# A change to a kernel

A Trainium2 kernel in raw Bass. Each change is traced through the code before it is run; then its result is given, and at the end why.

## The inputs

From the reference program:

~~~python
kernel_name = 'mk_gnn_resnorm_d4_gnn_r8_13d711'
~~~

The reference program's inputs, by name, type and shape:

~~~text
x: float32 [6250, 256]
src: int32 [106250]
dst: int32 [106250]
edge_weight: float32 [106250]
L0_gnn_W6: float32 [256, 256]
L0_gnn_b6: float32 [256]
L0_gnn_W7: float32 [256, 256]
L0_gnn_b7: float32 [256]
L0_gnn_Wp: float32 [256, 256]
L0_gnn_bp: float32 [256]
L1_gnn_w1: float32 [256, 128]
L1_gnn_b1: float32 [128]
L1_gnn_w2: float32 [128, 256]
L1_gnn_b2: float32 [256]
L1_gnn_gcn_w: float32 [256, 1]
L1_gnn_gcn_b: float32 [1]
L2_gnn_W1: float32 [256, 512]
L2_gnn_b1: float32 [256]
L2_gnn_W2: float32 [256, 256]
L2_gnn_b2: float32 [256]
L2_gnn_w_ih: float32 [768, 256]
L2_gnn_w_hh: float32 [768, 256]
L2_gnn_b_ih: float32 [768]
L2_gnn_b_hh: float32 [768]
L2_gnn_gamma: float32 [256]
L2_gnn_beta: float32 [256]
L3_gnn_W_f: float32 [128, 256]
L3_gnn_W_b: float32 [128, 256]
L3_gnn_bias_param: float32 [256]
~~~

## The kernel

This version passes the check below. Parts that the changes do not touch are left out, as marked.

~~~python
from contextlib import ExitStack
import concourse.bass as bass
from concourse import mybir
ALU = mybir.AluOpType
ACT = mybir.ActivationFunctionType
AX_X = mybir.AxisListType.X
F32 = mybir.dt.float32
BF16 = mybir.dt.bfloat16
F16 = mybir.dt.float16
I32 = mybir.dt.int32
I16 = mybir.dt.int16
ds = bass.ds
P = 128
D = 256
GROUP = 4
RING = 8
SPAN = 24
# ... lines 18 to 43 left out
def countdown(engine, t, pairs):
    return (pairs - 1 - t) * 2 if isinstance(t, int) else engine.snap(t * -2 + (pairs - 1) * 2, min_val=0, max_val=2 * (pairs - 1))
def in_range(t, turns):
    return not isinstance(t, int) or 0 <= t < turns
class Chain:
    def __init__(self, engine, sem):
        self.engine, self.sem, self.count, self.start = engine, sem, 0, None
# ... lines 51 to 56 left out
        self.before, self.per_turn = self.count, per_turn
# ... lines 58 to 61 left out
def build(nc, A, out):
# ... lines 63 to 93 left out
    wt_dram = nc.dram_tensor("weights_transposed", [2, P, 2560], F32).ap()
    h6_dram = nc.dram_tensor("h6_table", [NBE * P, D], F32).ap()
    q_dram = nc.dram_tensor("q_table", [NBE * P, D], F32).ap()
    x2t_dram = nc.dram_tensor("x2_turned", [NBE * P // 2, 2 * D], F32).ap()
# ... lines 98 to 102 left out
    with ctx:
# ... lines 104 to 112 left out
        big = sb("big", [P, 3 * NBE * D // 2])
# ... lines 114 to 132 left out
        wc = spare(0, 1536).rearrange("p (k n) -> p k n", k=2)
        whh = spare(1536, 1536).rearrange("p (k n) -> p k n", k=2)
        gamma_bc, beta_bc = (spare(3072 + D * k, D) for k in range(2))
        x2t_k, xn_k = ([spare(a + 512 * k, 512) for k in range(2)] for a in (3584, 4608))
# ... lines 137 to 219 left out
        gru_rows = wbuf[0:6, 4 * D:6 * D].bitcast(BF16)
        gru_bias, rest_rows, hidden_bias = (ring[0:rows, LATER + a:LATER + a + n] for rows, a, n in ((6, 0, 4 * D), (6, 4 * D, 2 * D), (3, 6 * D, 2 * D)))
# ... lines 222 to 231 left out
        before = sb("before", [P, P])
# ... lines 233 to 263 left out
        x2_rest gru_rows values_ready slot_val slot_cp slot_prod slot_acc slot_eq slot_sel slot_w_ready pool_chain h_sum l0_ready staged one_hot mm accd d_staged
        d_t d_at d_m d_h d_m2 d_h7 d_res x_in wb_in consts_in col_ready col_done gate_step
        gate_done spa_in spa_out pass_ready p_split l2_oh l2_t l2_cp l2_p l2_add l2_silu
        l2_c l2_acc sqrt_in sqrt_out x2_done x2_mul x2_stat x2_agg x2_std x2_inv x2_out sp_waited p_diff p_high p_mid g_agg g_t1 g_a1 g_ab g_rz g_n
        g_tanh g_xn g_ms1 g_std1 g_ms2 g_std2 g_done gru_in x2t_in x2t_out x3_done x_bias f_out f_bias y_sum y_stat y_agg y_std y_inv y_out w5_in y_ready""".split()
        S = {n: sem(n) for n in names}
# ... lines 270 to 285 left out
        for name, (a, rows, width) in NAT.items():
            for r in range(rows if name != "W2" else 0):
# ... lines 288 to 295 left out
        def _(sp):
# ... lines 297 to 307 left out
            for name, (a, rows, width) in NAT.items():
                sp.dma_start(w_nat[:, a:a + rows * width].rearrange("p (r n) -> p r n", r=rows),
# ... lines 310 to 324 left out
            for k in range(2):
                for lo, hi in ((0, 512), (768, 2560)):
                    sp.dma_start(wt_dram[k, :, lo:hi], w_tr[:, k, lo:hi]).then_inc(S["wt_stored"], 16)
# ... lines 328 to 346 left out
                    load_rows(i, v, (2, 2, 5, 3, 3)[v])
            load_rows(LONG_TURNS, 0, 2)
            def store_h6(i, q):
                sp.wait_ge(S["d_h"], i * 2 + q + 1 + 2)
                sp.dma_start(dense_rows(h6_dram, i * 2 + q), hq[:, q, :]).then_inc(pair["h_out"][q], 16)
            with sp.Fori(0, PAIRS) as i:
                for q in range(2):
                    store_h6(i, q)
            sp.wait_ge(S["d_m"], NBE + 2)
            sp.dma_start(wbuf[:, 0:512].rearrange("p (k n) -> p k n", k=2), A["L0_gnn_W7"].rearrange("(k p) n -> p k n", p=P)).then_inc(S["wb_in"], 16)
            sp.dma_start(wbuf[:, 512:1024].rearrange("p (k n) -> p k n", k=2), A["L0_gnn_Wp"].rearrange("(k p) n -> p k n", p=P)).then_inc(S["wb_in"], 16)
            sp.wait_ge(S["places"], 1)
            sp.dma_start(x_sb[:, 0:NB - 1, :], A["x"][0:(NB - 1) * P, :].rearrange("(b p) f -> p b f", p=P)).then_inc(S["x_in"], 16)
            sp.dma_start(x_sb[0:LAST, NB - 1, :], A["x"][(NB - 1) * P:N, :]).then_inc(S["x_in"], 16)
            for q in range(2):
                sp.wait_ge(pair["h_out"][q], BASE["h_out"] + 16 * PAIRS)
            sp.dma_start(hq[:, 0, :], A["L0_gnn_bp"].partition_broadcast(P)).then_inc(S["x_in"], 16)
            sp.wait_ge(S["d_m2"], NBE + 2)
            sp.dma_start(wbuf[:, 0:256].rearrange("p (k n) -> p k n", k=2), A["L1_gnn_w1"].rearrange("(k p) n -> p k n", p=P)).then_inc(S["wb_in"], 16)
            sp.dma_start(wbuf[:, 256:512], A["L1_gnn_w2"]).then_inc(S["wb_in"], 16)
            sp.dma_start(bias_rows[0:1, 0:D], A["L1_gnn_b2"].rearrange("(a n) -> a n", a=1)).then_inc(S["wb_in"], 16)
            sp.wait_ge(S["slot_w_ready"], 2)
            sp.dma_start(loc_dram.rearrange("(g p n) -> p g n", p=P, n=P), slot_w.rearrange("p (g n) -> p g n", n=P)).then_inc(S["locs_out"], 16)
            sp.wait_ge(S["d_staged"], 2 * NBE)
            sp.wait_ge(S["locs_out"], 32)
            def load_slots(b, k, first):
                if not first:
                    sp.wait_ge(S["slot_sel"], b - 2)
                sp.dma_start(slot_rows[:, k, :], loc_dram[ds(b * EDGES, EDGES)].partition_broadcast(P)).then_inc(rows_in[k], 16)
            for b in range(5):
                load_slots(b, b % 3, b < 3)
            with sp.Fori(1, BATCHES // 3) as i:
                for k in range(3):
                    load_slots(i * 3 + 2 + k, (2 + k) % 3, False)
            sp.wait_ge(S["gate_done"], 1)
            sp.wait_ge(S["wt_stored"], 80)
            sp.dma_start(wbuf[:, 0:1024].rearrange("p (k n) -> p k n", k=2), wt_dram[:, :, 0:512].rearrange("k p n -> p k n")).then_inc(S["wb_in"], 16)
            def store_x2(i, k, n):
                sp.wait_ge(S["x2_done"], i + 1)
                apart(sp, S["sp_waited"])
                if not (isinstance(i, int) and i == 0):
                    sp.wait_ge(S["x2_out"], i * 16)
                apart(sp, S["sp_waited"])
                sp.dma_start(x2_dram[ds(n * P, 2 * P), :].rearrange("(q p) f -> p q f", p=P),
                             x2_buf[k].rearrange("p (q f) -> p q f", q=2)).then_inc(S["x2_out"], 16)
            def store_q(i, n):
                for q in range(2):
                    sp.wait_ge(S["d_h"], i * 2 + 4 + NBE)
                    apart(sp, S["sp_waited"])
                    sp.dma_start(dense_rows(q_dram, n + q), hq[:, q, :]).then_inc(pair["tab_out"][q], 16)
            def store_turn(t, par):
                n = countdown(sp, t, PAIRS)
                if in_range(t, PAIRS):
                    store_x2(t, par, n)
                if in_range(t - 2, PAIRS):
                    sp.wait_ge(S["d_at"], t * 2 + 2 * NBE)
                    apart(sp, S["sp_waited"])
                    if not (isinstance(t, int) and t == 2):
                        sp.wait_ge(S["x2t_out"], t * 16 - 32)
                    apart(sp, S["sp_waited"])
                    sp.dma_start(x2t_dram[ds((n + 4) * (P // 2), P), :], turned[:, par, :]).then_inc(S["x2t_out"], 16)
                if in_range(t - 4, PAIRS):
                    store_q(t - 4, n + 8)
            staggered(sp, PAIRS, 4, store_turn)
            sp.wait_ge(S["x2_out"], 16 * PAIRS)
            sp.wait_ge(S["x2t_out"], 16 * PAIRS)
            for q in range(2):
                sp.wait_ge(pair["tab_out"][q], BASE["tab_out"] + 16 * PAIRS)
            sp.wait_ge(S["gru_rows"], 1)
            sp.dma_start(gru_bias[0:3, 0:3 * D], A["L2_gnn_b_ih"].partition_broadcast(3)).then_inc(S["gru_in"], 16)
            sp.dma_start(gru_bias[0:3, 3 * D:4 * D], A["L2_gnn_b_hh"][2 * D:3 * D].partition_broadcast(3)).then_inc(S["gru_in"], 16)
            sp.dma_start(gru_bias[3:6, 0:3 * D], v_dram.rearrange("a n -> (a n)").partition_broadcast(3)).then_inc(S["gru_in"], 16)
# ... lines 419 to 433 stand in the diff
                    apart(sp, S["sp_waited"])
                    sp.wait_ge(S["x2t_in"], t * 16 + 32)
                    apart(sp, S["sp_waited"])
                    sp.dma_start(x2t_k[par], x2_turned(t + 2)).then_inc(S["x2t_in"], 16)
                i = t - 4
                if in_range(i, PAIRS):
                    sp.wait_ge(S["d_h"], i * 2 + 4 + 2 * NBE)
                    apart(sp, S["sp_waited"])
                    for q in range(2):
                        sp.dma_start(dense_rows(fwd_dram, i * 2 + q), hq[:, q, 0:P]).then_inc(pair["tab_out"][q], 16)
                        sp.dma_start(dense_rows(bwd_dram, i * 2 + q), hq[:, q, P:D]).then_inc(pair["tab_out"][q], 16)
            for t in range(4):
                state_turn(t, t % 2)
            with sp.Fori(0, (PAIRS - 7) // 2) as i:
                for k in range(2):
                    state_turn(i * 2 + 4 + k, k)
            for t in range(PAIRS - 3, PAIRS + 4):
                state_turn(t, t % 2)
            for q in range(2):
                sp.wait_ge(pair["tab_out"][q], BASE["tab_out"] + 48 * PAIRS)
            with sp.Fori(0, NBE) as n:
                sp.wait_ge(S["f_out"], n + 2)
                sp.dma_start(hq[:, 0, 0:P], dense_rows(fwd_dram, n)).then_inc(pair["fin_in"][0], 16)
                sp.dma_start(hq[:, 0, P:D], dense_rows(bwd_dram, n)).then_inc(pair["fin_in"][0], 16)
            with sp.Fori(0, PAIRS - 1) as i:
                sp.wait_ge(S["y_ready"], i + 1)
                sp.dma_start(out[ds(i * (2 * P), 2 * P), :].rearrange("(q p) f -> p q f", p=P), x_sb[:, ds(i * 2, 2), :]).then_inc(S["y_out"], 16)
            sp.wait_ge(S["y_ready"], PAIRS)
            sp.dma_start(out[(NB - 1) * P:N, :], x_sb[0:LAST, NB - 1, :]).then_inc(S["y_out"], 16)
            sp.wait_ge(S["y_out"], 16 * PAIRS)
        @block.gpsimd
        def _(pool):
            pool.memset(ident[:, :], 0.0).then_inc(S["consts"], 1)
            pool.memset(ones[:, :], 1.0).then_inc(S["consts"], 1)
            pool.memset(before[:, :], 1.0).then_inc(S["consts"], 1)
            pool.wait_ge(S["consts"], 3)
            pool.affine_select(out=ident[:, :], in_=ident[:, :], compare_op=ALU.not_equal, fill=1.0, base=0,
                               pattern=[[-1, P]], channel_multiplier=1).then_inc(S["consts"], 1)
            pool.affine_select(out=before[:, :], in_=before[:, :], compare_op=ALU.is_gt, fill=0.0, base=0,
                               pattern=[[1, P]], channel_multiplier=-1).then_inc(S["consts"], 1)
            pool.iota(iota_i[:, :], pattern=[[1, P]], base=0, channel_multiplier=0).then_inc(S["consts"], 1)
            pool.iota(tile_no_i[:, :], pattern=[[P, TG]], base=0, channel_multiplier=1).then_inc(S["consts"], 1)
            pool.iota(node_i[:, :], pattern=[[P, NBE]], base=0, channel_multiplier=1).then_inc(S["consts"], 1)
            pool.iota(node_no_i[:, :], pattern=[[1, 1]], base=0, channel_multiplier=1).then_inc(S["consts"], 1)
            pool.iota(blk_s[:, :], pattern=[[1, TC]], base=-1, channel_multiplier=0).then_inc(S["consts"], 1)
            pool.iota(pos_start[:, :], pattern=[[1, J]], base=0, channel_multiplier=J).then_inc(S["consts"], 1)
            def windows(rec, index, done):
                rows = rec.rearrange("(r s) w -> r (s w)", s=P)
                flat = win.rearrange("p g s w -> p g (s w)")
                for g in range(TG):
                    pool.indirect_dma_start(out=flat[:, g, :], out_offset=None, in_=rows,
                                            in_offset=bass.IndirectOffsetOnAxis(ap=index[:, g:g + 1], axis=0)).then_inc(done, 16)
            pool.wait_ge(S["flag_ready"], 1)
            unsorted = pool.value_load(flag_i[0:1, 0:1], min_val=0, max_val=E)
            with pool.If(unsorted > 0):
                pool.wait_ge(S["slow_pos"], 1)
                def scatter_slowly(j, first):
                    if not first:
                        pool.wait_ge(S["rec_d_done"], j * 16)
                    pool.tensor_copy(stage_i[:, 0, 0:1], pos_d[:, ds(j, 1)]).then_inc(S["slow_pos"], 1)
                    pool.tensor_copy(stage_r[:, 0, 0, :], pay[:, ds(j, 1), :].rearrange("p a w -> p (a w)")).then_inc(S["slow_pos"], 1)
                    pool.wait_ge(S["slow_pos"], j * 2 + 3)
                    apart(pool, S["pool_waited"])
                    pool.indirect_dma_start(out=rec_d, out_offset=bass.IndirectOffsetOnAxis(ap=stage_i[:, 0, 0:1], axis=0),
                                            in_=stage_r[:, 0, 0, :], in_offset=None).then_inc(S["rec_d_done"], 16)
                scatter_slowly(0, True)
                with pool.Fori(1, J) as j:
                    scatter_slowly(j, False)
                pool.wait_ge(S["rec_d_done"], J * 16)
            with pool.Else():
                pool.dma_start(rec_d.rearrange("(p j) w -> p (j w)", j=J), pay[:, 0:J, :].rearrange("p j w -> p (j w)")).then_inc(S["rec_d_done"], 16)
                pool.wait_ge(S["rec_d_done"], 16)
# ... lines 506 to 610 left out
        def _(pe):
            regs = [pe.alloc_register(f"pe_blk{j}") for j in range(8)]
            slot_regs = regs + [pe.alloc_register(f"pe_blk{j}") for j in range(8, BATCH)]
            pe.sem_inc(S["mm"], 8)
# ... lines 615 to 648 left out
            def out_degrees(first, last):
                with pe.Fori(first, last) as i:
                    for k in range(2):
                        pe.wait_ge(S["dego_oh"], i * 2 + k + 1)
                        for u in range(BATCH):
                            mm = pe.matmul(bank[7][:, 0:3 * NP], oh_k[k][:, u, :], prod_k[k][:, u, :], start=False, stop=False, skip_group_check=True)
# ... lines 655 to 674 left out
            pe.matmul(bank[7][:, 0:3 * NP], ones[:, :], zeros[:, 0:3 * NP], start=True, stop=False, skip_group_check=True)
# ... lines 676 to 713 left out
            def slot_sums(b, k):
                pe.wait_ge(S["slot_prod"], b + 1 + 3)
                for u in range(BATCH):
                    mm = pe.matmul(bank[7][:, 0:3 * NP], low_oh[k][:, u, :], high_val[k][:, u, :], start=False, stop=False, skip_group_check=True)
# ... lines 718 to 728 left out
            def scatter_pass(k, kk, slots, shift):
                def octet(o, v):
# ... lines 731 to 733 left out
                    for h in range(2):
                        pe.matmul(bank[(v + shift) % 3 * 2 + h][:, :].rearrange("p (b f) -> p b f", f=P), zero_row,
                                  zero_row.unsqueeze(1).to_broadcast([1, 512 // P, P]), start=True, stop=False, skip_group_check=True)
                    for u in range(RING):
# ... lines 738 to 743 left out
                        pe.matmul(sums[:, ds(b, 1), :].rearrange("p b f -> p (b f)"), oh[:, place, :], gbuf[:, u, 0:P],
                                  start=False, stop=True, skip_group_check=True).then_inc(S["mm"], 1)
# ... lines 746 to 800 left out
            for b in range(4, 8):
                pe.matmul(bank[b][:, 0:HALF], ident_b[:, :], zeros.bitcast(BF16)[:, 0:HALF], start=True, stop=False, skip_group_check=True)
            def second_pass(i, own, earlier, tiles=SPAN):
                for u in range(tiles):
# ... lines 805 to 817 left out
                    for k in range(2):
                        for h, (lo, hi) in enumerate(halves):
                            mm = pe.matmul(bank[4 + 2 * k + h][:, 0:hi - lo], low_k[2 * w + k][:, :, r:r + 1].rearrange("p n a -> p (n a)"),
                                           high_k[(u + 2 * RING) % 3][:, lo:hi], start=False, stop=False, skip_group_check=True)
# ... lines 822 to 859 left out
            pe.matmul(bank[7][:, 0:3 * NP], ones[:, :], zeros[:, 0:3 * NP], start=True, stop=False, skip_group_check=True)
# ... lines 861 to 865 left out
            pe.matmul(bank[0][0:1, 256:256 + D], ones[:, 0:1], zeros[:, :], start=True, stop=False, skip_group_check=True)
            with pe.Fori(0, NBE) as b:
                pe.wait_ge(S["col_ready"], b + 1)
                pe.matmul(bank[0][0:1, 256:256 + D], ones[:, 0:1], x_sb[:, ds(b, 1), :].rearrange("p a f -> p (a f)"),
                          start=False, stop=False, skip_group_check=True).then_inc(S["col_done"], 1)
# ... lines 871 to 875 left out
            pe.wait_ge(S["gate_step"], 2)
            for k in range(2):
                mm = pe.matmul(bank[1][:, 4:5], wbuf[:, k * P:(k + 1) * P], cols[:, 4 + k:5 + k], start=(k == 0), stop=(k == 1))
            mm.then_inc(S["pe_chain"], 1)
            pe.wait_ge(S["gate_step"], 3)
            pe.matmul(bank[1][0:1, 128:128 + D], cols[:, 6:7], wbuf[:, 256:512], start=True, stop=False)
            pe.matmul(bank[1][0:1, 128:128 + D], ones[0:1, 0:1], bias_rows[0:1, 0:D], start=False, stop=True).then_inc(S["pe_chain"], 1)
            pe.wait_ge(S["gate_step"], 4)
            pe.matmul(bank[4][:, 0:D], ones[0:1, :], staged_x[0:1, 1, :], start=True, stop=True).then_inc(S["pe_chain"], 1)
            node_sums()
            pe.wait_ge(S["wb_in"], 32 + 48 + 16)
            w_ab = wbuf[:, 0:1024].rearrange("p (k n) -> p k n", k=2)
            def d4_turn(t, par):
                i, k2 = t - 5, (par + 1) % 2
                if in_range(i, PAIRS):
                    pe.wait_ge(S["x2_done"], i + 1)
                    pe.wait_ge(S["d_at"], i * 2 + 2 * NBE)
                    for q in range(2):
                        for k in range(2):
                            mm = pe.transpose(bank[4 + k2][:, k * D + q * P:k * D + (q + 1) * P],
                                              x2_buf[k2][:, q * D + k * P:q * D + (k + 1) * P], ident[:, :])
                    mm.then_inc(S["d_t"], 2)
                i, k2 = t - 7, (par + 1) % 2
                if in_range(i, PAIRS):
                    pe.wait_ge(S["d_at"], i * 2 + 4 + 2 * NBE)
                    pe.wait_ge(S["p_diff"], i + 1)
                    pe.wait_ge(S["d_h"], i * 2 + NBE)
                    for q in range(2):
                        for k in range(2):
                            pe.matmul(bank[6 + k2][:, q * D:(q + 1) * D], turned[:, k2, k * D + q * P:k * D + (q + 1) * P], w_ab[:, k, 0:D], start=(k == 0), stop=False)
                        pe.matmul(bank[6 + k2][:, q * D:(q + 1) * D], ones_b[:, :], bias_parts[:, D:2 * D], start=False, stop=True)
                    for q in range(2):
                        for k in range(2):
                            mm = pe.matmul(bank[2 + k2][:, q * D:(q + 1) * D], turned[:, k2, k * D + q * P:k * D + (q + 1) * P], w_ab[:, k, D:2 * D], start=(k == 0), stop=(k == 1))
                    mm.then_inc(S["d_m"], 2)
            staggered(pe, PAIRS, 7, d4_turn)
            pe.wait_ge(S["pass_ready"], 1)
            def l2_products(i, first, last):
                for g in range(REST_GROUPS + 2 if last else GROUPS):
                    m = i * GROUPS + g
                    if runs(g, 1, first, last, REST_GROUPS):
                        h = g - 1
                        if h % 2 == 0:
                            pe.load(regs, blk_s[0:1, ds(i * SPAN + 4 * h, 8)])
                        pe.wait_ge(S["l2_cp"], m - 1 + 1 + 2)
                        for u in range(GROUP):
                            b = pe.snap(regs[4 * (h % 2) + u], min_val=0, max_val=NB - 1)
                            if u % 2 == 0:
                                pe.wait_ge(S["l2_add"], i * (SPAN // 2) + 2 * h + u // 2 + SPAN // 2 - 1)
                            for s in range(3):
                                mm = pe.matmul(bank[2 + u // 2][:, u % 2 * D:(u % 2 + 1) * D], oht[:, h % 2, u * P:(u + 1) * P],
                                               p3[:, s, ds(b, 1), :].rearrange("p a f -> p (a f)"), start=(s == 0), stop=(s == 2))
                            if u % 2:
                                mm.then_inc(S["l2_p"], 1)
                    if not last or g < REST_GROUPS:
                        pe.wait_ge(S["l2_oh"], i * SPAN + 4 * g + 4)
                        pe.wait_ge(S["l2_cp"], m + 1)
                        for u in range(GROUP):
                            mm = pe.transpose(bank[g % 2][:, u * P:(u + 1) * P], oh[:, (4 * g + u) % 12, :], ident[:, :])
                        mm.then_inc(S["l2_t"], 1)
                    if runs(g, 2, first, last, REST_GROUPS):
                        for u in range(GROUP):
                            t = 4 * (g - 2) + u
                            pe.wait_ge(S["l2_silu"], i * (SPAN // 2) + t // 2 + 1)
                            pe.wait_ge(S["l2_acc"], i * SPAN + t + 1)
                            pe.matmul(bank[4 + u][:, 0:D + 1], oh[:, t % 12, :], msg[:, t % RING, :], start=True, stop=True).then_inc(S["l2_c"], 1)
            in_groups(pe, FULL_TURNS, l2_products)
            pe.wait_ge(S["gru_rows"], 2)
            def products(i, q, par):
                A_b, B_b = bank[3 + 2 * q], bank[4 + 2 * q]
                if not (isinstance(i, int) and i == 0):
                    pe.wait_ge(S["g_n"], i * 2 - 1 + q)
# ... lines 948 to 963 stand in the diff
                    pe.wait_ge(S["g_agg"], i + 1)
                    if not (isinstance(i, int) and i == 0):
                        pe.wait_ge(S["g_a1"], i)
                    for q in range(2):
                        for k in range(2):
                            pe.transpose(bank[0][:, k * D + q * P:k * D + (q + 1) * P], staged_x[:, q, k * P:(k + 1) * P], ident[:, :])
                    for q in range(2):
                        mm = pe.matmul(bank[1][0:6, q * P:(q + 1) * P], ratio6[:, q, :], ident_b[:, :], start=True, stop=True)
                    mm.then_inc(S["g_t1"], 1)
                i, k2 = t - 5, (par + 1) % 2
                if in_range(i, PAIRS):
                    pe.wait_ge(S["d_staged"], i * 2 + 2 + 2 * NBE)
                    pe.wait_ge(S["d_at"], i * 2 + 2 + 3 * NBE)
                    for q in range(2):
                        for k in range(2):
                            mm = pe.transpose(bank[2][:, k * D + q * P:k * D + (q + 1) * P],
                                              x3_k[k2][:, q * D + k * P:q * D + (k + 1) * P], ident[:, :])
                    mm.then_inc(S["d_t"], 2)
# ... lines 982 to 994 stand in the diff
                        for k in range(2):
                            mm = pe.matmul(bank[7][:, q * D:(q + 1) * D], turned[:, 0, k * D + q * P:k * D + (q + 1) * P], w0[:, k, :], start=(k == 0), stop=(k == 1))
                    mm.then_inc(S["d_m"], 2)
            staggered(pe, PAIRS, 5, state_turn)
            pe.wait_ge(S["acc_clear"], 3)
            pe.wait_ge(S["pass_ready"], 2)
            scatter_pass(3, 2, blk_s, 0)
            scatter_pass(4, 3, blk_d, OCT % 3)
        @block.scalar
        def _(act):
            act.sem_inc(S["signs"], 2)
            act.sem_inc(S["slot_cp"], 3)
            for n in ("d_at", "d_h", "d_h7", "l2_cp"):
                act.sem_inc(S[n], 2)
            def count_blocks(k, kb, to):
                act.wait_ge(S["listed"], k + 1)
                act.activation(cols[:, 9:10], half_less[:, 0:1], ACT.Sign).then_inc(S["act_waited"], 1)
                with act.Fori(0, (NB + 1) // 2) as i:
                    for q in range(2):
                        b = i * 2 + q
                        act.wait_ge(S["signs"], b + (NB + 1) * k + 1)
                        act.activation(act_junk[q], kb, ACT.Sign, bias=half_less[:, ds(b, 1)], accum_out=to[:, ds(b, 1)]).then_inc(S["signs"], 1)
            count_blocks(0, dst_kb, signs_d)
            for m, (_, k, o) in enumerate(TURN):
                act.wait_ge(S["wt_turned"], m + 1)
                act.activation(w_tr[:, k, o:o + P], bank[4 + m % 3][:, 0:P], ACT.Copy).then_inc(S["wt_copied"], 1)
            act.wait_ge(S["wt_turned"], len(TURN) + 1)
            for m in range(2):
                act.activation(w_tr[:, m, 768:768 + 2 * D], bank[4 + m][:, :], ACT.Copy).then_inc(S["wt_copied"], 1)
                act.activation(w_tr[:, m, 768 + 2 * D:768 + 3 * D], bank[6][:, m * D:(m + 1) * D], ACT.Copy).then_inc(S["wt_copied"], 1)
            act.activation(w_nat[0:1, 1024:1024 + 2 * D], bank[1][0:1, :], ACT.Copy).then_inc(S["wt_copied"], 1)
            act.activation(w_nat[0:1, 1024 + 2 * D:1024 + 3 * D], bank[0][0:1, D:2 * D], ACT.Copy).then_inc(S["wt_copied"], 1)
            def copy_windows(dests, fills):
                for dst in dests:
                    for lo in range(0, TG, 4):
                        n = min(4, TG - lo) * P
                        act.wait_ge(S["win_turned"], fills + 1)
                        act.activation(dst[:, lo * P:lo * P + n], bank[4 + fills % 2][:, 0:n], ACT.Copy).then_inc(S["wt_copied"], 1)
                        fills += 1
                return fills
            def copy_values(b, k):
                act.wait_ge(S["slot_val"], b + 1 + 3)
                act.wait_ge(S["slot_prod"], b + 1)
                parts = bank[VAL_BANK[k]][:, 0:4 * BATCH].rearrange("p (u w) -> p u w", w=4)[:, :, 0:3]
                act.activation(val_pairs[k], parts.unsqueeze(3).to_broadcast([P, BATCH, 3, 2]), ACT.Copy).then_inc(S["slot_cp"], 1)
            sqrts = [0]
            def square_root(x):
                sqrts[0] += 1
                act.wait_ge(S["sqrt_in"], sqrts[0])
                act.activation(x, x, ACT.Sqrt).then_inc(S["sqrt_out"], 1)
            copy_windows((d_idx, d_loc, d_norm), 0)
            count_blocks(1, src_kb, signs_s)
            act.wait_ge(S["signs"], 2 * (NB + 1) + 2)
            for k, first in ((0, 0), (1, 3)):
                if k:
                    act.wait_ge(S["sums_done"], 1)
                for h in range(2):
                    n = (4 if h == 0 else TG - 4) * P
                    act.wait_ge(S["sums_t"], 2 * k + h + 1)
                    act.activation(turned_sums[:, h * 4 * P:h * 4 * P + n], bank[first + h][:, 0:n], ACT.Copy).then_inc(S["sums_c"], 1)
            act.wait_ge(S["l0_ready"], 1)
            act.wait_ge(S["first_staged"], WIDE)
            def stage(index, first, v):
                act.activation(stage_i[:, v, :], index[:, ds(first, RING)], ACT.Copy).then_inc(S["staged"], 1)
            def roots(i, v):
                act.wait_ge(S["di_z"], i * WIDE + v + 1)
                act.activation(z8[:, v, :], z8[:, v, :], ACT.Sqrt, bias=cols[:, 8:9]).then_inc(S["root"], 1)
            def roots_and_places(i, octets):
                for v in range(WIDE):
                    roots(i, v)
                    if v < octets:
                        stage(d_idx, i * LONG + LONG + v * RING, v)
# ... lines 1067 to 1152 left out
            def d4_functions(t, par):
# ... lines 1154 to 1160 left out
                if in_range(i, PAIRS):
                    act.wait_ge(S["d_t"], i * 2 + 4 + 2 * NBE)
                    act.wait_ge(S["d_m"], i * 2 + 2 * NBE)
                    if not (isinstance(i, int) and i < 2):
# ... lines 1165 to 1167 left out
                if in_range(i, PAIRS):
# ... lines 1169 to 1171 left out
                    if not (isinstance(i, int) and i == 0):
# ... lines 1173 to 1199 left out
            def state_functions(t, par):
                i, k2 = t, par
                if in_range(i, PAIRS):
                    act.wait_ge(S["g_t1"], i + 1)
                    if not (isinstance(i, int) and i < 2):
                        act.wait_ge(S["g_ab"], i * 2 - 2)
# ... lines 1206 to 1224 left out
                if in_range(i, PAIRS):
                    if not (isinstance(i, int) and i == 0):
                        act.wait_ge(S["g_xn"], i)
                    for q in range(2):
                        act.wait_ge(S["g_ab"], i * 2 + q + 1)
# ... lines 1230 to 1233 left out
                if in_range(i, PAIRS):
                    act.wait_ge(S["d_m"], i * 2 + 4 + 3 * NBE)
                    for q in range(2):
                        if not (isinstance(i, int) and i == 0):
# ... lines 1238 to 1262 left out
        def _(dve):
# ... lines 1264 to 1391 left out
            def split_rows(to, rows, rest, part):
                link(dve.tensor_copy(part, rows))
                link(dve.tensor_tensor(rest, rows, part, ALU.subtract))
# ... lines 1395 to 1728 left out
            def node_scores(i):
                dve.wait_ge(S["col_ready"], i * 2 + 2)
                if not (isinstance(i, int) and i == 0):
# ... lines 1732 to 1757 left out
            def d4_turn(t, par):
# ... lines 1759 to 1771 left out
                if in_range(i, PAIRS):
                    dve.wait_ge(S["x2_inv"], i + 1)
                    dve.wait_ge(S["d_t"], i * 2 + 2 * NBE)
                    if not (isinstance(i, int) and i < 2):
# ... lines 1776 to 1781 left out
                if in_range(i, PAIRS):
                    dve.wait_ge(S["p_high"], i + 1)
                    if not (isinstance(i, int) and i < 2):
# ... lines 1785 to 1793 left out
                if in_range(i, PAIRS):
                    dve.wait_ge(S["x2_stat"], i + 1)
                    if not (isinstance(i, int) and i < 2):
# ... lines 1797 to 1802 left out
                if in_range(i, PAIRS):
                    dve.wait_ge(S["x2_mul"], i + 1)
                    if not (isinstance(i, int) and i < 2):
# ... lines 1806 to 1815 left out
            dve.sem_inc(S["gru_rows"], 1)
            def split_six(to, rows):
                link(dve.tensor_copy(part_rows, rows))
                link(dve.tensor_tensor(rest_rows, rows, part_rows, ALU.subtract))
                link(dve.tensor_scalar(to, part_rows, sel6[:, 0:1], None, ALU.mult))
                link(dve.tensor_copy(part_rows, rest_rows))
                link(dve.tensor_tensor(rest_rows, rest_rows, part_rows, ALU.subtract))
                link(dve.scalar_tensor_tensor(to, part_rows, sel6[:, 1:2], to, ALU.mult, ALU.add))
                link(dve.scalar_tensor_tensor(to, rest_rows, sel6[:, 2:3], to, ALU.mult, ALU.add))
            def rows_of_biases():
                dve.wait_ge(S["gru_in"], 16 * 4)
                link(dve.tensor_tensor(gru_bias[0:3, 0:2 * D], gru_bias[0:3, 0:2 * D], hidden_bias, ALU.add))
                for c in (0, 2 * D):
                    split_six(gru_rows[:, c:c + 2 * D], gru_bias[:, c:c + 2 * D])
                dve.sem_inc(S["gru_rows"], 1)
            rows_of_biases()
            dve.wait_ge(S["acc_clear"], 2)
            link(dve.memset(msg[:, :, D:D + 1], 1.0))
            dve.sem_inc(S["pass_ready"], 1)
            def l2_sums(i, first, last):
                for g in range(REST_GROUPS + 3 if last else GROUPS):
                    if not last or g < REST_GROUPS:
                        dve.wait_ge(S["l2_c"], i * SPAN + 4 * g + 4)
                        for u in range(GROUP):
                            t = 4 * g + u
                            dve.tensor_scalar(oh[:, t % 12, :], iota[:, :], s_loc[:, ds(i * SPAN + t, 1)], None, ALU.is_equal).then_inc(S["l2_oh"], 1)
                    if runs(g, 3, first, last, REST_GROUPS):
                        for u in range(GROUP):
                            t = 4 * (g - 3) + u
                            if t % RING == 0:
                                dve.load(regs, blk_s[0:1, ds(i * SPAN + t, RING)])
                            b = dve.snap(regs[t % RING], min_val=0, max_val=NB - 1)
                            dve.wait_ge(S["l2_c"], i * SPAN + t + 1 + 12)
                            dve.wait_ge(S["l2_acc"], i * SPAN + t + 4)
                            to = acc[:, ds(b, 1), :].rearrange("p a f -> p (a f)")
                            dve.tensor_tensor(to, bank[4 + u][:, 0:D + 1], to, ALU.add).then_inc(S["l2_acc"], 1)
                    if runs(g, 1, first, last, REST_GROUPS):
                        r = (g - 1) % GROUPS
                        dve.wait_ge(gd[r], (i + (g - 1) // GROUPS) * (GROUP * 16) + THIRD_BASE + GROUP * 16)
                        for t in range(4 * (g - 1), 4 * g, 2):
                            dve.wait_ge(S["l2_p"], i * (SPAN // 2) + t // 2 + 1 + 4)
                            dve.wait_ge(S["l2_c"], i * SPAN + t + 6)
                            both = slice(t % RING, t % RING + 2)
                            rows = third_pairs[t // 2 % (SPAN // 2)].rearrange("p (r f) -> p r f", r=2)
                            dve.tensor_tensor(msg[:, both, 0:D], bank[2 + t // 2 % 2][:, :].rearrange("p (r f) -> p r f", r=2),
                                              rows, ALU.add).then_inc(S["l2_add"], 1)
            in_groups(dve, FULL_TURNS, l2_sums)
            dve.wait_ge(S["l2_acc"], TILES + 4)
            dve.sem_inc(S["g_done"], 1)
            counts = acc[:, :, D:D + 1].rearrange("p b a -> p (b a)")
            inverse_n, ratio = sm["t_b"][:, 0:NBE], sm["t_incl"][:, 0:NBE]
            link(dve.tensor_scalar(inverse_n, counts, 1e-8, None, ALU.add))
            link(dve.reciprocal(inverse_n, inverse_n))
            link(dve.tensor_tensor(ratio, counts, inverse_n, ALU.mult))
            link(dve.tensor_scalar(sm["t_a"][:, 0:NBE], counts, 1.0, None, ALU.add))
            square_root(sm["t_a"][:, 0:NBE])
            link(dve.tensor_copy(sm["ri"][:, 0:NBE], sm["t_a"][:, 0:NBE]))
            def mean_messages(i):
                if not (isinstance(i, int) and i == 0):
                    dve.wait_ge(S["g_t1"], i)
                dve.tensor_copy(ratio6[:, :, 3:6], ratio[:, ds(i * 2, 2)].unsqueeze(2).to_broadcast([P, 2, 3]))
                for q in range(2):
                    n = i * 2 + q
                    o = dve.tensor_scalar(staged_x[:, q, :], acc[:, ds(n, 1), 0:D].rearrange("p a f -> p (a f)"), inverse_n[:, ds(n, 1)], None, ALU.mult)
                o.then_inc(S["g_agg"], 1)
            def moments(rows, stats_2, mv_2, done):
                apart(dve, S["waited"])
                for q in range(2):
                    o = dve.bn_stats(stats_2[:, q, :], rows(q))
                link(o)
                apart(dve, S["waited"])
                for q in range(2):
                    o = dve.bn_aggr(mv_2[:, q, :], stats_2[:, q, :])
                link(o)
                dve.sem_inc(done, 1)
            pair_rows = lambda a: a.rearrange("p (q f) -> p q f", q=2)
            half_row = lambda a: lambda q: a[:, q * D:(q + 1) * D]
            def residual(i, k2):
                dve.wait_ge(S["g_std1"], i + 1)
                inverse = std_k[k2].rearrange("p q a -> p (q a)")
                dve.reciprocal(inverse, inverse)
                dve.tensor_tensor(pair_of(i), pair_of(i), on_both(beta_bc), ALU.add)
                new = half_row(xn_k[k2])
                for q in range(2):
                    o = dve.scalar_tensor_tensor(new(q), new(q), mv_k[k2][:, q, 0:1], gamma_bc, ALU.subtract, ALU.mult)
                link(o)
                for q in range(2):
                    o = dve.scalar_tensor_tensor(x_of(i * 2 + q), new(q), std_k[k2][:, q, :], x_of(i * 2 + q), ALU.mult, ALU.add)
                link(o)
                moments(lambda q: x_of(i * 2 + q), stats_y[k2], mv_y[k2], S["g_ms2"])
            def new_state(i, k2):
                dve.wait_ge(S["g_tanh"], i + 1)
                dve.wait_ge(S["x2_rest"], 16)
                new = pair_rows(xn_k[k2])
                link(dve.tensor_tensor(new, pair_of(i), n_sb[:, :, :], ALU.subtract))
                link(dve.tensor_tensor(new, new, rz[:, :, D:2 * D], ALU.mult))
                link(dve.tensor_tensor(new, new, n_sb[:, :, :], ALU.add))
                dve.sem_inc(S["g_xn"], 1)
                moments(half_row(xn_k[k2]), stats_k[k2], mv_k[k2], S["g_ms1"])
            def normal_pair(i, k2):
                dve.wait_ge(S["g_std2"], i + 1)
                inverse = std_y[k2].rearrange("p q a -> p (q a)")
                link(dve.reciprocal(inverse, inverse))
                if not (isinstance(i, int) and i < 2):
                    dve.wait_ge(S["d_t"], i * 2 + 3 * NBE)
                    dve.wait_ge(S["x3_done"], i - 1)
                for q in range(2):
                    o = dve.tensor_scalar(half_row(x3_k[k2])(q), x_of(i * 2 + q), mv_y[k2][:, q, 0:1], std_y[k2][:, q, :], ALU.subtract, ALU.mult)
                o.then_inc(S["d_staged"], 2)
            def candidates(i):
                for q in range(2):
                    dve.wait_ge(S["g_rz"], i * 2 + q + 1)
                    link(dve.tensor_tensor(n_sb[:, q, :], bank[4 + 2 * q][:, D:2 * D], rz[:, q, 0:D], ALU.mult))
                    dve.tensor_tensor(n_sb[:, q, :], bank[4 + 2 * q][:, 0:D], n_sb[:, q, :], ALU.add).then_inc(S["g_n"], 1)
            def state_turn(t, par):
                if in_range(t - 4, PAIRS):
                    residual(t - 4, par)
                if in_range(t - 3, PAIRS):
                    new_state(t - 3, (par + 1) % 2)
                if in_range(t, PAIRS):
                    mean_messages(t)
                if in_range(t - 5, PAIRS):
                    normal_pair(t - 5, (par + 1) % 2)
                if in_range(t - 2, PAIRS):
                    candidates(t - 2)
            for t in range(7):
                state_turn(t, t % 2)
            with dve.Fori(0, (PAIRS - 7) // 2) as i:
                chain.enter(i, 24)
                for k in range(2):
                    state_turn(i * 2 + 7 + k, (7 + k) % 2)
            chain.leave((PAIRS - 7) // 2)
            for t in range(PAIRS, PAIRS + 5):
                state_turn(t, t % 2)
            dve.wait_ge(S["x3_done"], PAIRS)
            dve.wait_ge(S["acc_clear"], 3)
            half_of = lambda n, lo: x_sb[:, ds(n, 1), lo:lo + P].rearrange("p a f -> p (a f)")
            sum_of = lambda n, lo: acc[:, ds(n, 1), lo:lo + P].rearrange("p a f -> p (a f)")
            def own_rows(n, u):
                if u == 2:
                    dve.wait_ge(pair["fin_in"][0], BASE["fin_in"] + n * 32 + 32)
                    dve.scalar_tensor_tensor(half_of(n, 0), hq[:, 0, 0:P], sm["ri"][:, ds(n, 1)], half_of(n, 0), ALU.mult, ALU.add)
                if u == 5:
                    dve.scalar_tensor_tensor(half_of(n, P), hq[:, 0, P:D], sm["dis"][:, ds(n, 1)], half_of(n, P), ALU.mult, ALU.add).then_inc(S["f_out"], 1)
            def forward_rows(n, u):
                if u == 2:
                    dve.wait_ge(S["f_out"], NBE + 2)
                    dve.tensor_tensor(x_of(n), x_of(n), bias_bc[:, :], ALU.add).then_inc(S["f_bias"], 1)
                if u == 5:
                    dve.wait_ge(S["f_bias"], n + 1)
                    dve.scalar_tensor_tensor(half_of(n, 0), sum_of(n, 0), sm["ri"][:, ds(n, 1)], half_of(n, 0), ALU.mult, ALU.add).then_inc(S["y_sum"], 1)
            dve.tensor_copy(numbers, iota[:, :]).then_inc(S["pass_ready"], 1)
            dve.wait_ge(S["pass_ready"], 2)
            octet_pass(2, s_loc, first_of_octet[:, 0, :], 0, own_rows, 0)
            octet_pass(3, d_loc, first_of_octet[:, 1, :], P, forward_rows, OCT % 3)
            dve.wait_ge(S["y_sum"], NBE)
            def last_turn(t, par):
# ... lines 1973 to 1991 left out
                if in_range(i, PAIRS):
                    dve.wait_ge(S["y_sum"], i + 1 + NBE)
                    if not (isinstance(i, int) and i < 2):
# ... lines 1995 to 2000 left out
                if in_range(i, PAIRS):
                    dve.wait_ge(S["y_stat"], i + 1)
                    if not (isinstance(i, int) and i < 2):
# ... lines 2004 to 2026 left out
~~~

## The check

Each version is built for the chip and then run in the instruction-level simulator with its race detector on. The run must end, and the outputs must be finite and agree with the reference within bounds. A version can fail by a data race, a semaphore race, a deadlock, NaN or inf, wrong values, a read of memory that it has not written, or a refusal by the build. The simulator fills memory that was never written with NaN and refuses most reads of bytes that still belong to an earlier tile. The race detector takes semaphore waits and drains, with what follows from them, as order. Queue order serves between TensorE's matmuls and transposes, except in the row-tile case below; on another engine it does not order a compute instruction's write after an earlier compute instruction's read, whatever the distance. It also counts as data races, when nothing orders them, two engines on one PSUM bank and 32-partition quadrant, reads included; two matmuls from different row tiles of one tiling mode into one bank and quadrant; and two Pool instructions in which different Q7 cores both read or both write the same 16 partitions, the cores being counted from each operand's start partition. A wait on an engine's compute instruction covers its earlier compute instructions. Most reads of SBUF or PSUM bytes last written under another tensor's name are refused, padding included.

## Change 1, to the kernel above

~~~diff
--- before.py
+++ after.py
@@ -419,15 +419,16 @@
             sp.dma_start(hidden_bias, A["L2_gnn_b_hh"][0:2 * D].partition_broadcast(3)).then_inc(S["gru_in"], 16)
             sp.wait_ge(S["g_done"], 1)
             x2_turned = lambda i: x2t_dram[ds(i * P, P), :]
-            sp.dma_start(wc, wt_dram[:, :, 768:1536].rearrange("k p n -> p k n")).then_inc(S["w5_in"], 16)
             sp.dma_start(x2t_k[0], x2_turned(0)).then_inc(S["x2t_in"], 16)
-            sp.dma_start(whh, wt_dram[:, :, 1536:2304].rearrange("k p n -> p k n")).then_inc(S["w5_in"], 16)
+            sp.dma_start(whh, wt_dram[:, :, 1536:2304].rearrange("k p n -> p k n")).then_inc(S["gru_in"], 16)
+            sp.dma_start(wc, wt_dram[:, :, 768:1536].rearrange("k p n -> p k n")).then_inc(S["gru_in"], 16)
+            sp.wait_ge(S["x2t_in"], 16)
+            sp.dma_start(x2t_k[1], x2_turned(1)).then_inc(S["x2t_in"], 16)
+            sp.wait_ge(S["gru_in"], 96)
             sp.dma_start(x_sb[:, :, :], x2_dram.rearrange("(b p) f -> p b f", p=P)).then_inc(S["x2_rest"], 16)
             for t, n in ((gamma_bc, "L2_gnn_gamma"), (beta_bc, "L2_gnn_beta")):
                 sp.dma_start(t, A[n].partition_broadcast(P)).then_inc(S["w5_in"], 16)
             sp.dma_start(wbuf[:, 0:512].rearrange("p (k n) -> p k n", k=2), wt_dram[:, :, 2304:2560].rearrange("k p n -> p k n")).then_inc(S["w5_in"], 16)
-            sp.wait_ge(S["x2t_in"], 16)
-            sp.dma_start(x2t_k[1], x2_turned(1)).then_inc(S["x2t_in"], 16)
             def state_turn(t, par):
                 if in_range(t + 2, PAIRS):
                     sp.wait_ge(S["g_ab"], t * 2 + 2)
@@ -948,16 +949,15 @@
                 agg = [agg_t[par][:, k * D + q * P:k * D + (q + 1) * P] for k in range(2)]
                 state = [x2t_k[par][:, k * D + q * P:k * D + (q + 1) * P] for k in range(2)]
                 rows = ratio_rows[par][:, q * P:(q + 1) * P]
+                pe.matmul(A_b[:, :], rows, gru_rows[:, 0:2 * D], start=True, stop=False)
+                pe.matmul(B_b[:, :], rows, gru_rows[:, 2 * D:4 * D], start=True, stop=False, skip_group_check=True)
                 for k in range(2):
-                    pe.matmul(A_b[:, :], agg[k], wc[:, k, 0:2 * D], start=(k == 0), stop=False)
                     pe.matmul(A_b[:, :], state[k], whh[:, k, 0:2 * D], start=False, stop=False)
-                pe.matmul(A_b[:, :], rows, gru_rows[:, 0:2 * D], start=False, stop=True)
+                    pe.matmul(B_b[:, D:2 * D], state[k], whh[:, k, 2 * D:3 * D], start=False, stop=(k == 1), skip_group_check=True)
                 for k in range(2):
-                    pe.matmul(B_b[:, 0:D], agg[k], wc[:, k, 2 * D:3 * D], start=(k == 0), stop=False)
-                pe.matmul(B_b[:, 0:D], rows, gru_rows[:, 2 * D:3 * D], start=False, stop=True)
-                for k in range(2):
-                    pe.matmul(B_b[:, D:2 * D], state[k], whh[:, k, 2 * D:3 * D], start=(k == 0), stop=False)
-                pe.matmul(B_b[:, D:2 * D], rows, gru_rows[:, 3 * D:4 * D], start=False, stop=True).then_inc(S["g_ab"], 1)
+                    pe.matmul(A_b[:, :], agg[k], wc[:, k, 0:2 * D], start=False, stop=(k == 1))
+                    mm = pe.matmul(B_b[:, 0:D], agg[k], wc[:, k, 2 * D:3 * D], start=False, stop=(k == 1), skip_group_check=True)
+                mm.then_inc(S["g_ab"], 1)
             def state_turn(t, par):
                 i = t
                 if in_range(i, PAIRS):
@@ -982,13 +982,15 @@
                 i, k2 = t - 1, (par + 1) % 2
                 if in_range(i, PAIRS):
                     if isinstance(i, int) and i == 0:
-                        pe.wait_ge(S["w5_in"], 16 * 5)
+                        pe.wait_ge(S["gru_in"], 16 * 6)
                     pe.wait_ge(S["g_a1"], i + 1)
                     pe.wait_ge(S["x2t_in"], i * 16 + 16)
                     for q in range(2):
                         products(i, q, k2)
                 i = t - 5
                 if in_range(i, PAIRS):
+                    if isinstance(i, int) and i == 0:
+                        pe.wait_ge(S["w5_in"], 16 * 3)
                     pe.wait_ge(S["d_at"], i * 2 + 4 + 3 * NBE)
                     pe.wait_ge(S["d_h"], i * 2 + 2 + 2 * NBE)
                     for q in range(2):
~~~

### Trace

1. The diff, hunk by hunk.
 - SP: `whh` and `wc` loads move from `w5_in` to `gru_in`. The `x2t_k[1]` load with its `x2t_in` wait moves ahead of the `x_sb` load. A new `sp.wait_ge(S["gru_in"], 96)` stands before the `x_sb` load. `gamma_bc`, `beta_bc` and `wbuf[:, 0:512]` stay on `w5_in`.
 - PE `products`: the order and start/stop flags change over banks 3+2q and 4+2q. The bias matmul now comes first, over all 512 columns of `B_b`.
 - PE `state_turn`: the `products(0)` gate changes from `w5_in` 80 to `gru_in` 96. A new wait for `w5_in` 48 stands before the `t - 5` matmuls.

2. Counts on `gru_in`. SP issues `b_ih`, `b_hh`, `v_dram` and `hidden_bias`: 4 x 16 = 64. Then `whh` and `wc` bring it to 96. DVE waits `gru_in` 16*4 in `rows_of_biases`. Can a `whh` increment help to meet that 64? SP issues `whh` only after `sp.wait_ge(S["g_done"], 1)`, and DVE does `dve.sem_inc(S["g_done"], 1)` long after the 64 wait. The 64 can be met only by the first four. The 96 is the total, so the new SP and PE waits can each be met only by all six loads. This closes.

3. Counts on `w5_in`. `gamma_bc`, `beta_bc` and `wbuf` give 3 x 16 = 48, and PE waits 16*3. No unreachable value appears in the printed lines. The 80 of the old version is replaced.

4. `x2t_in`. The load of `x2_turned(0)` gives 16, SP waits 16, and the load of `x2_turned(1)` gives 32. SP turn 0 waits `g_ab` 2 and `x2t_in` 32, then loads `x2_turned(2)` into `x2t_k[0]`. PE `products(0)` waits `x2t_in` 16, and turn i=1 waits 32. Each load is issued after the previous count was met, so the values stay unambiguous. `g_ab` 2 comes from both `products` of pair 0, which need `gru_in` 96; SP has issued those loads by then. There is no cycle.

5. PSUM flags in `products`, q=0: `A_b` is bank 3, `B_b` is bank 4. The first matmul on `A_b` writes 512 columns with `start=True`, so all bits of the bank are cleared and set again. The two state and two agg matmuls then add. On `B_b` the bias matmul covers columns 0..511 with `start=True`; state adds in D:2D and agg adds in 0:D. Previously `B_b` had two groups with a start each, opened one after the other; now one start covers both, so no second start clears the bits. The PSUM rules are kept.
 Operands: `gru_rows` is `wbuf[0:6, 4 * D:6 * D]` bitcast to BF16, which is 4D = 1024 columns. `[:, 2 * D:4 * D]` is 512 columns, and its halves land where the old 2D:3D and 3D:4D pieces landed. The output is exactly one 2 KiB bank. The sums are the same terms in another order.

6. Reuse of `B_b` and `A_b`. For i=1, q=0 the wait is `g_n` >= 1; `candidates(0)` increments to 1 after q=0 reads bank 4 in both halves. For q=1 the wait is 2. A middle pair i=5, q=1 waits 10, reached by pair 4, q=1. The wait stands before the new first matmul. ACT's read of bank 3 lies before `g_rz`, which DVE waits for before `g_n`. `g_ab` is now attached to the final k=1 agg matmul; matmuls complete in program order according to the Trainium skill's TensorE page, so it covers both banks. This closes.

7. What the old PE wait for 80 covered, load by load.
 - `wc`, `whh`: now under `gru_in` 96, before `products(0)`. Closed.
 - `wbuf[:, 0:512]`: first read through `w0` in the `t - 5` block, after the new wait when i is the Python integer 0. The body of `staggered` is left out, so whether t=5 is unrolled for PE is not visible; nothing is rested on it.
 - `gamma_bc`, `beta_bc`: read by DVE in `residual`. Which wait orders these now?

8. DVE turn 4 runs `residual(0, 0)`. It begins with `dve.wait_ge(S["g_std1"], 1)`, then `dve.tensor_tensor(pair_of(i), pair_of(i), on_both(beta_bc), ALU.add)`, then two `scalar_tensor_tensor` with `gamma_bc`. No `w5_in` wait is printed there.
 Chain backwards: `g_std1` is the ACT answer to `g_ms1`, raised in `new_state(0)` at DVE turn 3. `new_state(0)` waits `g_tanh` 1 and `x2_rest` 16. `g_tanh` follows `g_n`, which follows `g_rz`, which follows `g_ab`, which follows PE `products(0)` at PE turn 1. That used to sit behind `w5_in` 80 and so carried gamma and beta along. It now sits behind `gru_in` 96, which counts neither of them.

9. Does `x2_rest` 16 help? It belongs to the `x_sb` load, issued before the gamma and beta loads on the same SP queue. The Trainium skill's DMA page says completion is not ordered by queue; in any case an earlier DMA's semaphore says nothing of a later one. It does not close the gap.

10. Does the new PE wait for 48 help? It stands in PE turn 5, if it is emitted there at all (step 7 leaves that open), after the block waiting for `d_staged` `i * 2 + 2 + 2 * NBE` with i=0. That count needs `normal_pair(0)`, run by DVE at turn 5, after `residual(0)` in DVE order. So the PE wait, if emitted, comes after the gamma read, never before it. PE turns 0 to 4 contain no `w5_in` wait.

11. Could a left-out ACT line wait on `w5_in`? ACT `state_functions` is partly left out (1206 to 1262). A wait for the former total there would now never be met, since only 48 arrives. ACT has no visible use of gamma or beta, and the printed order carried them through PE. On the printed lines, nothing orders the DMA writes of `beta_bc` and `gamma_bc` against the DVE reads.

12. Kind of failure. Both buffers are `spare` slices; the spare storage is shared, and its earlier contents are not visible. The loads are issued several turns before the read, so they will usually have landed and the values would be right. The missing order is what the race detector reports, whatever the timing. `residual(0)` lies before the loop, so it is met on the first pairs.

13. Weighing. Semaphore totals, PSUM flags, bank reuse and the moved `x2t_k[1]` load all close. The certain fault is the lost order between the SP loads of `beta_bc` and `gamma_bc` and the DVE reads in `residual(0)`; the possible one is the `w0` wait inside `staggered`, which would be the same kind. The forecast is a data race on `beta_bc`, then `gamma_bc`.

Verdict before the run: it fails with a data race (chance of passing: 10 in 100).

### Result

The version failed with a data race.

~~~text
RaceCondition: Single-core race (core 0)
READ(big) without proper synchronization with prior op WRITE(big) that updates w5_in to 32, but this READ only waited on w5_in >= 0. The prior op is SDMA packets on HWDGE queue of SP (qSPDynamicHW) engines 0,1,2,3,4,5,6,7,8,9,10,11,12,13,14,15 (#393 on engine 0).
Prior Instruction I-482 :  SP DMACopy out=[dt.float32@big_set+16128:[[19200, 128], [1, 256]]] in=[dt.float32@in_L2_gnn_beta_set:[[0, 128], [1, 256]]] queue=qSPDynamicHW mode=Copy oob_is_err=True cce_op=AluOpType.bypass single_packet=False ant_dge_precooked=True  update:S[w5_in]+=16
Current Instruction I-17779 : DVE TensorTensor out=[dt.float32@big_set:[[19200, 128], [1, 512]]] in=[dt.float32@big_set:[[19200, 128], [1, 512]], dt.float32@big_set+16128:[[19200, 128], [0, 2], [1, 256]]] op=AluOpType.add 
~~~

## Trying a fix

Steps 7 and 8 found this. The unsynchronised write that takes `w5_in` to 32 is I-482, the `beta_bc` load; gamma's took it to 16. I-17779 is the `TensorTensor` on `pair_of(0)` in `residual(0)`, with `w5_in >= 0`. DVE needs the full 48 first, since 32 could be filled early by `wbuf`.

~~~diff
--- before.py
+++ after.py
@@ -1894,4 +1894,6 @@
             half_row = lambda a: lambda q: a[:, q * D:(q + 1) * D]
             def residual(i, k2):
+                if isinstance(i, int) and i == 0:
+                    dve.wait_ge(S["w5_in"], 16 * 3)
                 dve.wait_ge(S["g_std1"], i + 1)
                 inverse = std_k[k2].rearrange("p q a -> p (q a)")
~~~

DVE unrolls turns 0 to 6, so `residual(0)` gets the wait, ahead of both the beta and gamma reads; later pairs follow it. The total of 48 needs no DVE progress beyond `g_done`, so no cycle arises. PE's `t - 5` work follows `d_staged` and thus this wait, which covers `w0` even if its own wait were lost. The remaining risk is a left-out reader that leaned on the old 80, or a fault hidden in the new matmul order. Chance of passing: 88 in 100.

The patched version passed the check.

The passing run confirms that the DVE wait for all 48 orders the beta and gamma reads after their loads; the patched version was not run on a chip. The patch cures the fault and keeps the whole change. The `reciprocal` of `residual(0)` waits too, though it reads neither buffer; the wait could also stand just before the `beta_bc` add. PE's own `w5_in` wait was not tested alone.

## Why change 1 failed

The deciding rule, that only a load's full completion count shows its data landed, is on the Trainium skill's DMA page. Before the change, PE's wait for `w5_in` 80 counted all five loads and stood ahead of `products` of pair 0, so DVE inherited it. A chip has the same hazard: a late load would give stale beta or gamma. How often was not measured; `new_state(0)` awaits the large `x_sb` load, issued just before them, only one turn before `residual(0)`.

The trace in hindsight. Step 8 decided it, with steps 9 and 10 shutting the `x2_rest` and PE routes; all three conclusions hold. The counts recompute: 64 and 96 on `gru_in`, 48 on `w5_in`, `g_n` 10 for pair 5, q=1. Step 6 rested on left-out ACT lines for the bank 3 read, and step 11 left open a `w5_in` wait in left-out ACT lines; the race report shows that none ordered this read. Step 7's doubt whether `staggered` unrolls PE turn 5 is not settled, but does not matter in the patched version: the DVE wait for 48 stands before `normal_pair(0)` and its `d_staged`, for which PE waits before it reads `w0`. The gamma race of step 13 was not reported separately; the same wait covers it.

To carry over. When loads are moved off a semaphore or its wait is moved later, list every buffer the old total covered, including those read by another engine that inherited the order through a chain of waits, and check that each first read still comes after a wait, on its own engine or inherited, that counts its load in full.
